# A change to a kernel

A Trainium2 kernel in raw Bass. Each change is traced through the code before it is run; then its result is given, and at the end why.

## The inputs

From the reference program:

~~~python
kernel_name = 'mk_seq_postln_d1_jaxref_r8_59e7ca'
~~~

The reference program's inputs, by name, type and shape:

~~~text
L0_attn_x: float32 [32, 256, 128]
L0_attn_W_in: float32 [512, 128]
L0_attn_conv_w: float32 [256, 1, 4]
L0_attn_conv_b: float32 [256]
L0_attn_W_x: float32 [33, 256]
L0_attn_A_log: float32 [256, 16]
L0_attn_D_param: float32 [256]
L0_attn_W_dt: float32 [256, 1]
L0_attn_b_dt: float32 [256]
L0_attn_W_out: float32 [128, 256]
L0_ffn_w1_w: float32 [512, 128]
L0_ffn_w1_s: float32 [512]
L0_ffn_w2_w: float32 [512, 128]
L0_ffn_w2_s: float32 [512]
L0_ffn_h1_w: float32 [512, 512]
L0_ffn_h1_s: float32 [512]
L0_ffn_h2_w: float32 [512, 512]
L0_ffn_h2_s: float32 [512]
L0_ffn_w3_w: float32 [128, 512]
L0_ffn_w3_s: float32 [128]
~~~

## The kernel

This version passes the check below. Parts that the changes do not touch are left out, as marked.

~~~python
from contextlib import ExitStack
import numpy as np
import concourse.bass as bass
from concourse import mybir
F32 = mybir.dt.float32
ALU = mybir.AluOpType
ACT = mybir.ActivationFunctionType
P = 128
SEQS, SEQ, DM = 32, 256, 128
DI, NS, TAPS = 256, 16, 4
NC = DI // P
HID = 512
NH = HID // P
TB = 512
NT = TB // P
PER = TB // SEQ
NB = SEQS * SEQ // TB
SN, SD = 8, 16
NG = NS // SN
GT = 4
GROUPS = NG * DI // SD // GT
TILES = GROUPS * GT
STEPS = TILES // 2
HALF = STEPS // NC
PARITIES = 2
LOADS = NC * PARITIES
SLOTS = 3
DA_RING = 8
H_PAIRS = 4
P_PAIRS = 4
AHEAD = 6
EPS = 1e-5
CW, CB, DP, WD, BD = 0, 4, 5, 6, 7
CHP = 8
def states_of(k):
    return (0, 0, 1, 1, 1, 1, 0, 0)[k]
def build(nc, xT, xtok, win, wx, chp, alog, cwrow, sel, wout, w1, w2, h1, h2, w3, scales, w3s, ident_in, out):
    with ExitStack() as ctx:
        def sb(name, shape, dt=F32):
            return ctx.enter_context(nc.sbuf_tensor(name, shape, dt))
        def ps(name, shape):
            return ctx.enter_context(nc.psum_tensor(name, shape, F32))
        def sem(name):
            return ctx.enter_context(nc.semaphore(name))
        win_sb = sb("win_sb", [P, 2 * DI])
        wc1 = sb("wc1", [P, TAPS, P])
# ... lines 47 to 53 left out
        chp_sb = sb("chp_sb", [P, NC, CHP])
# ... lines 55 to 59 left out
        mhalf, eps = sb("mhalf", [P, NT]), sb("eps", [P, NT])
        xT_sb = sb("xT_sb", [P, TB])
        xtok_sb = sb("xtok_sb", [P, NT, DM])
        conv = sb("conv", [P, TB])
        xs = sb("xs", [P, 2, NC, TB])
        zs = sb("zs", [P, 2, NC, TB])
        rows = sb("rows", [P, P])
        soft = sb("soft", [P, NC, TB])
        dts = sb("dts", [P, NC, TB])
        xds = sb("xds", [P, NC, TB])
        brep = sb("brep", [P, 2, NG, TB])
        crep = sb("crep", [P, 2, NG, TB])
        dtr = sb("dtr", [P, SLOTS, GT, TB])
        xdr = sb("xdr", [P, SLOTS, GT, TB])
# ... lines 74 to 85 left out
        yo = r2
# ... lines 87 to 90 left out
        scr_rows = nc.dram_tensor("scr_rows", [2, 2 * NS, TB], F32, kind="Internal").ap()
        scr_dt = nc.dram_tensor("scr_dt", [2, NC, PARITIES, SD, GT, TB], F32, kind="Internal").ap()
        scr_xd = nc.dram_tensor("scr_xd", [2, NC, PARITIES, SD, GT, TB], F32, kind="Internal").ap()
        U = [ps(f"U{i}", [P, TB]) for i in range(2)]
        X = ps("X", [P, TB])
        Y = [ps(f"Y{c}", [P, TB]) for c in range(NC)]
        G = [ps(f"G{i}", [P, TB]) for i in range(3)]
# ... lines 98 to 102 left out
        s_dt0, s_xd0 = sem("s_dt0"), sem("s_xd0")
        s_xT, s_xtok = sem("s_xT"), sem("s_xtok")
        s_ip, s_conv0, s_tap, s_c1, s_xs = sem("s_ip"), sem("s_conv0"), sem("s_tap"), sem("s_c1"), sem("s_xs")
        s_z, s_zc, s_zs = sem("s_z"), sem("s_zc"), sem("s_zs")
        s_pr, s_rows, s_store = sem("s_pr"), sem("s_rows"), sem("s_store")
        s_b = [[sem(f"s_b{par}{g}") for g in range(NG)] for par in range(2)]
        s_c = [[sem(f"s_c{par}{g}") for g in range(NG)] for par in range(2)]
        s_dtb, s_pre, s_soft, s_dt, s_xd = sem("s_dtb"), sem("s_pre"), sem("s_soft"), sem("s_dt"), sem("s_xd")
        s_dts = [sem(f"s_dts{c}") for c in range(NC)]
        s_xds = [sem(f"s_xds{c}") for c in range(NC)]
        s_dtr = [sem(f"s_dtr{i}") for i in range(SLOTS)]
        s_xdr = [sem(f"s_xdr{i}") for i in range(SLOTS)]
        s_X, s_start = sem("s_X"), sem("s_start")
        s_dA, s_u, s_h, s_p, s_y = sem("s_dA"), sem("s_u"), sem("s_h"), sem("s_p"), sem("s_y")
        s_gate, s_op = sem("s_gate"), sem("s_op")
# ... lines 118 to 123 left out
        s_r2, s_l2, s_rs2, s_yo, s_out = sem("s_r2"), sem("s_l2"), sem("s_rs2"), sem("s_yo"), sem("s_out")
        def halves(x):
            return x.rearrange("p (s t) -> p s t", s=PER)
        def flat(x):
            return x.rearrange("p a b -> p (a b)")
        def tile_of(x, t):
            return x[:, t * P:(t + 1) * P]
        G0, G1, G2, Y0, Y1 = G[0][:], G[1][:], G[2][:], Y[0][:], Y[1][:]
        BROWS0, BDT0 = U[1][:], G2
        BROWS, BDT = G1, G2
        BZ, BC1 = G2, G1
        BOUT, BX1, BW3 = Y1, Y1, G0
        BGATE = (G2, G1, Y1, G2)
        BUP = (Y1, G2, G1, G0)
        BH1 = (G0, G1, G2, G0)
        BH2 = (G1, G2, G0, G1)
        BLAST = (U[0][:], U[1][:], X[:], Y0)
        def bank_in(b):
            return G0 if b < 2 else Y0
        def rows_of(b, t):
            return scr_rows[b % 2, :, t * P:(t + 1) * P]
        def load_of(k):
            c, i = divmod(k, GROUPS // NC)
            return c, i % PARITIES, i < PARITIES
        def group_no(b, c, e):
            return LOADS * b + PARITIES * c + e
        def slot_of(b, k):
            c, e, _ = load_of(k)
            return group_no(b, c, e) % SLOTS
        def rounds(run):
            for j in range(NB + 2):
                run(j, j < NB, j + 2 < NB, j + 1 < NB, 1 <= j <= NB, j >= 2)
        block = ctx.enter_context(nc.Block())
        @block.sync
        def _(sp):
            def load_xT(b):
                sp.dma_start(xT_sb[:], xT[:, bass.ts(b, TB)]).then_inc(s_xT, 16)
            def store_rows(b, ts):
                for t in ts:
                    sp.dma_start(rows_of(b, t), rows[t * 2 * NS:(t + 1) * 2 * NS, :]).then_inc(s_store, 16)
            def spread_rows(b):
                for g in (0, 1):
                    for o, s_o, at in ((brep, s_b, 0), (crep, s_c, NS)):
                        piece = scr_rows[b % 2, at + g * SN:at + (g + 1) * SN, :]
                        sp.dma_start(o[:, b % 2, g, :], piece.unsqueeze(1).to_broadcast([SN, SD, TB])).then_inc(s_o[b % 2][g], 16)
            def store_steps(b, c, scr, x, s_stored):
                to = scr[b % 2, c].rearrange("e d q t -> q (e d) t")
                sp.dma_start(to, x[:, c, :]).then_inc(s_stored[c], 16)
            def spread_steps(b, c, e, scr, o, s_o):
                slot = group_no(b, c, e) % SLOTS
                piece = scr[b % 2, c, e].rearrange("d q t -> d (q t)")
                sp.dma_start(flat(o[:, slot, :, :]), piece.unsqueeze(0).to_broadcast([SN, SD, GT * TB])).then_inc(s_o[slot], 16)
            load_xT(0)
            sp.dma_start(wc1[:], cwrow.to_broadcast([P, TAPS * P])).then_inc(s_cw, 16)
            sp.dma_start(wx_sb[:], wx.rearrange("(c p) m -> p c m", p=P)).then_inc(s_wx, 16)
            sp.dma_start(ident[:], ident_in).then_inc(s_ident, 16)
            sp.dma_start(sel_sb[:], sel).then_inc(s_sel, 16)
            sp.dma_start(sc_sb[:], scales).then_inc(s_weights, 16)
            sp.dma_start(wout_sb[:], wout.rearrange("(c p) m -> p c m", p=P)).then_inc(s_weights, 16)
            sp.wait_ge(s_rows, 1)
            store_rows(0, range(0, NT, 2))
            sp.wait_ge(s_store, 16 * NT)
            spread_rows(0)
            for c in range(NC):
                for scr, x, s_x, s_stored in ((scr_dt, dts, s_dt, s_dts), (scr_xd, xds, s_xd, s_xds)):
                    sp.wait_ge(s_x, 1 + c)
                    store_steps(0, c, scr, x, s_stored)
                for e in range(PARITIES if c == 0 else 1):
                    sp.wait_ge(s_dts[c], 16)
                    spread_steps(0, c, e, scr_dt, dtr, s_dtr)
                    sp.wait_ge(s_xds[c], 16)
                    spread_steps(0, c, e, scr_xd, xdr, s_xdr)
                if c == 0:
                    sp.wait_ge(s_z, 2)
                    load_xT(1)
            sp.dma_start(w1_sb[:], w1).then_inc(s_weights, 16)
            sp.dma_start(w2_sb[:], w2).then_inc(s_weights, 16)
            sp.dma_start(h1_sb[:], h1.rearrange("(c p) m -> p c m", p=P)).then_inc(s_weights, 16)
# ... lines 202 to 204 left out
            def run(j, scan, intake, front, back, tail):
                I, A, F, T = j + 2, j + 1, j - 1, j - 2
                if scan and j > 0:
                    sp.wait_ge(s_u, TILES * j)
                    spread_steps(j, 1, 0, scr_xd, xdr, s_xdr)
                if scan:
                    sp.wait_ge(s_dA, TILES * j + 3 * GT)
                    spread_steps(j, 1, 1, scr_dt, dtr, s_dtr)
                if intake:
                    sp.wait_ge(s_c1, A + 1)
                    sp.wait_ge(s_z, 2 * A + 2)
                    load_xT(I)
                if scan:
                    if back:
                        sp.wait_ge(s_r1, F + 1)
                    sp.dma_start(xtok_sb[:], xtok[bass.ts(j, TB), :].rearrange("(t p) m -> p t m", p=P)).then_inc(s_xtok, 16)
                    sp.wait_ge(s_u, TILES * j + 3 * GT)
                    spread_steps(j, 1, 1, scr_xd, xdr, s_xdr)
                if front:
                    sp.wait_ge(s_rows, A + 1)
                    store_rows(A, range(NT))
                    sp.wait_ge(s_store, 16 * NT * (A + 1))
                    spread_rows(A)
                if tail:
                    sp.wait_ge(s_yo, T + 1)
                    sp.dma_start(out[bass.ts(T, TB), :].rearrange("(t p) m -> p t m", p=P), yo[:]).then_inc(s_out, 16)
                if front:
                    sp.wait_ge(s_dt, 2 * A + 1)
                    store_steps(A, 0, scr_dt, dts, s_dts)
                    sp.wait_ge(s_xd, 2 * A + 1)
                    store_steps(A, 0, scr_xd, xds, s_xds)
                    sp.wait_ge(s_dts[0], 16 * (A + 1))
                    spread_steps(A, 0, 0, scr_dt, dtr, s_dtr)
                    sp.wait_ge(s_xds[0], 16 * (A + 1))
                    spread_steps(A, 0, 0, scr_xd, xdr, s_xdr)
                    sp.wait_ge(s_dA, TILES * j + 7 * GT)
                    spread_steps(A, 0, 1, scr_dt, dtr, s_dtr)
                    sp.wait_ge(s_dt, 2 * A + 2)
                    store_steps(A, 1, scr_dt, dts, s_dts)
                    sp.wait_ge(s_xd, 2 * A + 2)
                    store_steps(A, 1, scr_xd, xds, s_xds)
                    sp.wait_ge(s_u, TILES * j + 7 * GT)
                    spread_steps(A, 0, 1, scr_xd, xdr, s_xdr)
                    sp.wait_ge(s_dts[1], 16 * (A + 1))
                    sp.wait_ge(s_dA, TILES * A)
                    spread_steps(A, 1, 0, scr_dt, dtr, s_dtr)
                    sp.wait_ge(s_xds[1], 16 * (A + 1))
            rounds(run)
            sp.wait_ge(s_out, 16 * NB)
        @block.gpsimd
        def _(pool):
            def add_dt(b, c):
                pool.wait_ge(s_soft, 2 * b)
                nc.gpsimd.tensor_tensor(dts[:, c, :], dts[:, c, :], soft[:, c, :], ALU.add).then_inc(s_dt, 1)
            def times_dt(b, c):
                pool.wait_ge(s_dt, 2 * b + 1 + c)
                pool.wait_ge(s_xs, 2 * b + 1 + c)
                if b > 0:
                    pool.wait_ge(s_xds[c], 16 * b)
                nc.gpsimd.tensor_tensor(xds[:, c, :], dts[:, c, :], xs[:, b % 2, c, :], ALU.mult).then_inc(s_xd, 1)
            def output_term(b, v):
                g = states_of(v // 2)
                if v in (0, HALF // 2):
                    pool.wait_ge(s_c[b % 2][g], 16 * (b // 2 + 1))
                if v >= P_PAIRS or b > 0:
                    pool.wait_ge(s_y, GROUPS * b + (v - P_PAIRS) // 2 + 1)
                pool.wait_ge(s_h, TILES * b + 2 * v + 2)
                hs, qs = 2 * (v % H_PAIRS), 2 * (v % P_PAIRS)
                nc.gpsimd.tensor_tensor(pb[:, qs:qs + 2, :], hb[:, hs:hs + 2, :],
                                        crep[:, b % 2, g:g + 1, :].to_broadcast([P, 2, TB]), ALU.mult).then_inc(s_p, 1)
            def rsqrt(mv, ve, rs, s_l, s_rs, b):
                pool.wait_ge(s_l, 2 * b + 2)
                nc.gpsimd.tensor_tensor(ve[:], mv[:, :, 1], eps[:], ALU.add).then_inc(s_rs, 1)
                pool.wait_ge(s_rs, 2 * b + 1)
                nc.gpsimd.tensor_tensor(rs[:], ve[:], mhalf[:], ALU.pow).then_inc(s_rs, 1)
            def normalise(o, r, mv, ve, rs, s_l, s_rs, s_cent, s_o, b):
                rsqrt(mv, ve, rs, s_l, s_rs, b)
                nc.gpsimd.tensor_tensor(o[:], r[:], mv[:, :, 0:1].to_broadcast([P, NT, DM]), ALU.subtract).then_inc(s_cent, 1)
                pool.wait_ge(s_rs, 2 * b + 2)
                pool.wait_ge(s_cent, b + 1)
                nc.gpsimd.tensor_tensor(o[:], o[:], rs[:].unsqueeze(2).to_broadcast([P, NT, DM]), ALU.mult).then_inc(s_o, 1)
            nc.gpsimd.memset(mhalf[:], -0.5).then_inc(s_zero, 1)
            nc.gpsimd.memset(eps[:], EPS).then_inc(s_zero, 1)
            pool.wait_ge(s_win, 16)
            pool.wait_ge(s_cw, 16)
            nc.gpsimd.tensor_tensor(wc1[:], wc1[:], win_sb[:, P:DI].unsqueeze(1).to_broadcast([P, TAPS, P]), ALU.mult).then_inc(s_wc1, 1)
            pool.wait_ge(s_soft0, 4)
            pool.wait_ge(s_dt, 1)
            nc.gpsimd.tensor_tensor(dts[:, 1, :], dts[:, 1, :], soft[:, 1, :], ALU.add).then_inc(s_dt, 1)
            pool.wait_ge(s_xd, 1)
            times_dt(0, 1)
            def run(j, scan, intake, front, back, tail):
                I, A, F, T = j + 2, j + 1, j - 1, j - 2
                for v in range(STEPS):
                    if v == 4 and back:
                        rF = r1[:, F % 2, :, :]
                        normalise(rF, rF, mv1, ve1, rs1, s_l1, s_rs1, s_cent1, s_x1, F)
                    if v == 10 and tail:
                        if j == NB + 1:
                            rsqrt(mv2, ve2, rs2, s_l2, s_rs2, T)
                            continue
                        normalise(yo, r2, mv2, ve2, rs2, s_l2, s_rs2, s_cent2, s_yo, T)
                    if v in (7, 8) and back:
                        for m in range(2 * (v - 7), 2 * (v - 7) + 2):
                            pool.wait_ge(s_sg, 4 * F + 1 + m)
                            pool.wait_ge(s_upc, 4 * F + 1 + m)
                            nc.gpsimd.tensor_tensor(hid[:, m, :], hid[:, m, :], up[:, m, :], ALU.mult).then_inc(s_hid, 1)
                    if v == 11 and front:
                        add_dt(A, 0)
                        times_dt(A, 0)
                    if v == 12 and front:
                        add_dt(A, 1)
                    if v == 13 and front:
                        times_dt(A, 1)
                    if scan:
                        output_term(j, v)
            rounds(run)
        @block.scalar
        def _(act):
            def decay(b, u):
                k, q = divmod(u, GT)
                c, e, fresh = load_of(k)
                slot = slot_of(b, k)
                if fresh and q == 0:
                    act.wait_ge(s_dtr[slot], 16 * (group_no(b, c, e) // SLOTS + 1))
                if u >= DA_RING or b > 0:
                    act.wait_ge(s_h, TILES * b + u - DA_RING + 1)
                nc.scalar.activation(halves(dA[:, u % DA_RING, :])[:, :, 1:SEQ], halves(dtr[:, slot, q, :])[:, :, 1:SEQ],
                                     ACT.Exp, scale=negA[:, u:u + 1]).then_inc(s_dA, 1)
            def fill_X(b, i):
                g = i % 2
                if i < 2:
                    act.wait_ge(s_b[b % 2][g], 16 * (b // 2 + 1))
                if b > 0 or i > 0:
                    act.wait_ge(s_u, TILES * b + (0, 2 * GT, 6 * GT)[i])
                nc.scalar.activation(X[:], brep[:, b % 2, g, :], ACT.Copy).then_inc(s_X, 1)
            def conv_first(b):
                act.wait_ge(s_ip, b + 1)
                nc.scalar.activation(conv[:], bank_in(b), ACT.Identity, bias=chp_sb[:, 0, CB:CB + 1],
                                     scale=chp_sb[:, 0, CW + TAPS - 1:CW + TAPS]).then_inc(s_conv0, 1)
            def silu_conv(b, c):
                if c == 0:
                    act.wait_ge(s_tap, 3 * b + 3)
                    last = nc.scalar.activation(xs[:, b % 2, 0, :], conv[:], ACT.Silu)
                else:
                    act.wait_ge(s_c1, b + 1)
                    last = nc.scalar.activation(xs[:, b % 2, 1, :], BC1, ACT.Silu, bias=chp_sb[:, 1, CB:CB + 1])
                last.then_inc(s_xs, 1)
            def copy_z(b, c):
                act.wait_ge(s_z, 2 * b + 1 + c)
                nc.scalar.activation(zs[:, b % 2, c, :], BZ, ACT.Copy).then_inc(s_zc, 1)
            def silu_z(b):
                act.wait_ge(s_zc, 2 * b + 2)
                z = flat(zs[:, b % 2, :, :])
                nc.scalar.activation(z, z, ACT.Silu).then_inc(s_zs, 1)
            def copy_rows(b):
                act.wait_ge(s_pr, b + 1)
                if b > 0:
                    act.wait_ge(s_store, 16 * NT * b)
                nc.scalar.activation(rows[:], (BROWS if b else BROWS0)[:, 0:P], ACT.Copy).then_inc(s_rows, 1)
            def softplus_pre(b):
                act.wait_ge(s_dtb, b + 1)
                for c in range(NC):
                    act.wait_ge(s_dts[c], 16 * b)
                    act.wait_ge(s_xd, 2 * b - 1 + c)
                    for f, o in ((ACT.Abs, soft), (ACT.Relu, dts)):
                        nc.scalar.activation(o[:, c, :], BDT, f, bias=chp_sb[:, c, BD:BD + 1],
                                             scale=chp_sb[:, c, WD:WD + 1]).then_inc(s_pre, 1)
            def softplus_ln(b):
                a = flat(soft)
                act.wait_ge(s_pre, 4 * b)
                nc.scalar.activation(a, a, ACT.Exp, scale=-1.0).then_inc(s_soft, 1)
                act.wait_ge(s_soft, 2 * b - 1)
                nc.scalar.activation(a, a, ACT.Ln, bias=1.0).then_inc(s_soft, 1)
            def softplus_part(c, f):
                o = soft if f == ACT.Abs else dts
                nc.scalar.activation(o[:, c, :], BDT0, f, bias=chp_sb[:, c, BD:BD + 1],
                                     scale=chp_sb[:, c, WD:WD + 1]).then_inc(s_pre0, 1)
            def softplus_rest(c):
                act.wait_ge(s_pre0, 2 * c + 2)
                nc.scalar.activation(soft[:, c, :], soft[:, c, :], ACT.Exp, scale=-1.0).then_inc(s_soft0, 1)
                act.wait_ge(s_soft0, 2 * c + 1)
                nc.scalar.activation(soft[:, c, :], soft[:, c, :], ACT.Ln, bias=1.0).then_inc(s_soft0, 1)
            def gelu(o, kind, banks, s_in, s_done, b, ms):
                for m in ms:
                    act.wait_ge(s_in, 4 * b + 1 + m)
                    nc.scalar.activation(o[:, m, :], banks[m], ACT.Gelu, scale=sc_sb[:, kind, m:m + 1]).then_inc(s_done, 1)
            nc.scalar.dma_start(win_sb[:], win).then_inc(s_win, 16)
            nc.scalar.dma_start(chp_sb[:], chp).then_inc(s_chp, 16)
            nc.scalar.dma_start(negA[:], alog).then_inc(s_alog, 16)
            act.preload_act_table_set("silu_and_others")
            act.wait_ge(s_chp, 16)
            conv_first(0)
            silu_conv(0, 1)
            silu_conv(0, 0)
            act.preload_act_table_set("natural_log_exp_and_others")
            copy_rows(0)
            act.wait_ge(s_rows, 1)
            for t in range(1, NT, 2):
                nc.scalar.dma_start(rows_of(0, t), rows[t * 2 * NS:(t + 1) * 2 * NS, :]).then_inc(s_store, 16)
            act.wait_ge(s_dtb, 1)
            softplus_part(0, ACT.Abs)
# ... lines 407 to 411 left out
            act.wait_ge(s_alog, 16)
            nc.scalar.activation(negA[:], negA[:], ACT.Exp).then_inc(s_aexp, 1)
            act.wait_ge(s_aexp, 1)
            nc.scalar.mul(negA[:], negA[:], -1.0).then_inc(s_aneg, 1)
# ... lines 416 to 422 left out
            def run(j, scan, intake, front, back, tail):
                I, A, F, T = j + 2, j + 1, j - 1, j - 2
                if j == 1:
                    act.wait_ge(s_weights, 16 * 8)
                for v in range(STEPS):
                    for u in (2 * v + AHEAD, 2 * v + AHEAD + 1):
                        if u < TILES and scan:
                            decay(j, u)
                        if u >= TILES and front:
                            decay(A, u - TILES)
                    if v == 3 and scan:
                        fill_X(j, 1)
                    if v == 11 and scan:
                        fill_X(j, 2)
                    if v == 0 and j == 0:
                        conv_first(1)
                    if v == 1 and tail:
                        gelu(g2, 3, BH2, s_h2, s_g2, T, (0, 1))
                    if v == 3 and front:
                        copy_z(A, 0)
                    if v == 4 and tail:
                        gelu(g2, 3, BH2, s_h2, s_g2, T, (2, 3))
                    if v == 5 and front:
                        copy_z(A, 1)
                    if v == 6:
                        if back:
                            act.wait_ge(s_x1t, F + 1)
                            nc.scalar.activation(x1T[:], BX1, ACT.Copy).then_inc(s_x1c, 1)
                        if front:
                            silu_conv(A, 0)
                            silu_conv(A, 1)
                        if j == 0:
                            silu_z(0)
                        for m in range(NH) if back else ():
                            act.wait_ge(s_ga, 4 * F + 1 + m)
                            nc.scalar.activation(hid[:, m, :], BGATE[m], ACT.Silu,
                                                 scale=sc_sb[:, 0, m:m + 1]).then_inc(s_sg, 1)
                            act.wait_ge(s_up, 4 * F + 1 + m)
                            nc.scalar.activation(up[:, m, :], BUP[m], ACT.Copy,
                                                 scale=sc_sb[:, 1, m:m + 1]).then_inc(s_upc, 1)
                        if front:
                            silu_z(A)
                            act.preload_act_table_set("natural_log_exp_and_others")
                    if v == 9 and front:
                        copy_rows(A)
                        softplus_pre(A)
                    if v == 10 and front:
                        softplus_ln(A)
                    if v == 11 and intake:
                        conv_first(I)
                    if v == 12 and back:
                        gelu(g1, 2, BH1, s_h1, s_g1, F, (0, 1))
                    if v == 14 and back:
                        gelu(g1, 2, BH1, s_h1, s_g1, F, (2, 3))
                    if v == 15 and front:
                        fill_X(A, 0)
            rounds(run)
        @block.vector
        def _(dve):
            def taps(b):
                for s in range(1, TAPS):
                    k = TAPS - 1 - s
                    if s == 1:
                        dve.wait_ge(s_conv0, b + 1)
                    else:
                        dve.wait_ge(s_tap, 3 * b + s - 1)
                    acc = halves(conv[:])[:, :, s:SEQ]
                    nc.vector.scalar_tensor_tensor(out=acc, in0=halves(bank_in(b))[:, :, 0:SEQ - s],
                                                   scalar=chp_sb[:, 0, CW + k:CW + k + 1], in1=acc,
                                                   op0=ALU.mult, op1=ALU.add).then_inc(s_tap, 1)
            def gate(b, c):
                dve.wait_ge(s_y, GROUPS * b + GROUPS // NC * (c + 1))
                dve.wait_ge(s_zs, b + 1)
                if b > 0:
                    dve.wait_ge(s_op, b)
                nc.vector.tensor_tensor(gT[:, c, :], Y[c][:], zs[:, b % 2, c, :], ALU.mult).then_inc(s_gate, 1)
            def stats(r, st, mv, s_r, s_l, b):
                dve.wait_ge(s_r, b + 1)
                for t in range(NT):
                    last = nc.vector.bn_stats(st[:, t, :], r[:, t, :])
                last.then_inc(s_l, 1)
                dve.wait_ge(s_l, 2 * b + 1)
                nc.vector.memset(taker[:], 0.0)
                for t in range(NT):
                    last = nc.vector.bn_aggr(mv[:, t, :], st[:, t, :])
                last.then_inc(s_l, 1)
# ... lines 509 to 520 left out
            def run(j, scan, intake, front, back, tail):
                I, A, F, T = j + 2, j + 1, j - 1, j - 2
                for v in range(STEPS):
# ... lines 524 to 576 left out
                    elif v == 5 and tail:
                        dve.wait_ge(s_w3, T + 1)
                        if T > 0:
                            dve.wait_ge(s_out, 16 * T)
                        nc.vector.tensor_tensor(flat(r2[:]), BW3, flat(x1[:, T % 2, :, :]), ALU.add).then_inc(s_r2, 1)
                        stats(r2, st2, mv2, s_r2, s_l2, T)
                    if v == 9 and scan:
# ... lines 584 to 588 left out
        def _(pe):
            def in_proj(b):
                nc.tensor.matmul(bank_in(b), win_sb[:, 0:P], xT_sb[:], start=True, stop=True).then_inc(s_ip, 1)
            def in_conv(b):
                for s in range(TAPS):
                    last = nc.tensor.matmul(halves(BC1)[:, :, s:SEQ], wc1[:, TAPS - 1 - s, :],
                                            halves(xT_sb[:])[:, :, 0:SEQ - s], start=(s == 0), stop=(s == TAPS - 1),
                                            skip_group_check=True)
                last.then_inc(s_c1, 1)
            def z_proj(b, c):
                nc.tensor.matmul(BZ, win_sb[:, DI + c * P:DI + (c + 1) * P], xT_sb[:], start=True, stop=True).then_inc(s_z, 1)
            def rows_proj(b):
                for c in (0, 1) if b else (1, 0):
                    pe.wait_ge(s_xs, (2 * b + 1 + c) if b else 2 - c)
                    for t in range(NT):
                        quarter = slice(t * 2 * NS, (t + 1) * 2 * NS)
                        last = nc.tensor.matmul((BROWS if b else BROWS0)[quarter, 0:P], wx_sb[:, c, 0:2 * NS],
                                                tile_of(xs[:, b % 2, c, :], t), start=(c == (0 if b else 1)),
                                                stop=(c == (1 if b else 0)), skip_group_check=True,
                                                tile_position=(0, t * 2 * NS))
                last.then_inc(s_pr, 1)
            def dt_proj(b):
                for c in range(NC):
                    last = nc.tensor.matmul(BDT if b else BDT0, wx_sb[:, c, 2 * NS:2 * NS + 1].to_broadcast([P, P]),
                                            xs[:, b % 2, c, :], start=(c == 0), stop=(c == NC - 1))
                last.then_inc(s_dtb, 1)
            def start_sum(b, c):
                if b > 0:
                    pe.wait_ge(s_gate, 2 * b - 1 + c)
                pe.wait_ge(s_xs, 2 * b + 1 + c)
                nc.tensor.matmul(Y[c][:], diagD[:, c, :], xs[:, b % 2, c, :], start=True, stop=False,
                                 skip_group_check=True).then_inc(s_start, 1)
            def sum_group(b, k):
                c, e, _ = load_of(k)
                pe.wait_ge(s_p, STEPS * b + 2 * k + 2)
                for q in range(GT):
                    rows32 = slice(q * 2 * SD, (q + 1) * 2 * SD)
                    last = nc.tensor.matmul(Y[c][rows32, :], sel_sb[:, e, :], pb[:, (GT * k + q) % (2 * P_PAIRS), :],
                                            start=False, stop=(k % (GROUPS // NC) == GROUPS // NC - 1),
                                            skip_group_check=True, tile_position=(0, q * 2 * SD))
                last.then_inc(s_y, 1)
            def hidden(to, w, m, x, s_x, s_done, b):
                for k in range(NH):
                    if m == 0:
                        pe.wait_ge(s_x, 4 * b + 1 + k)
                    last = nc.tensor.matmul(to, w[:, k, m * P:(m + 1) * P], x[:, k, :], start=(k == 0), stop=(k == NH - 1))
                last.then_inc(s_done, 1)
            def gate_proj(b, m):
                nc.tensor.matmul(BGATE[m], w1_sb[:, m * P:(m + 1) * P], x1T[:], start=True, stop=True).then_inc(s_ga, 1)
            def up_proj(b, m):
                nc.tensor.matmul(BUP[m], w2_sb[:, m * P:(m + 1) * P], x1T[:], start=True, stop=True).then_inc(s_up, 1)
            def down_last(b):
                pe.wait_ge(s_g2, 4 * b + 4)
                for t in range(NT):
                    for k in range(NH):
                        last = nc.tensor.matmul(BLAST[t][:, 0:P], tile_of(g2[:, k, :], t), w3_sb[:, k, :],
                                                start=(k == 0), stop=(k == NH - 1), skip_group_check=True)
                    last.then_inc(s_w3t, 1)
            def down(b):
                pe.wait_ge(s_w3s, 1)
                pe.wait_ge(s_g2, 4 * b + 4)
                for k in range(NH):
                    for t in range(NT):
                        last = nc.tensor.matmul(tile_of(BW3, t), tile_of(g2[:, k, :], t), w3_sb[:, k, :],
                                                start=(k == 0 and t == 0), stop=(k == NH - 1), skip_group_check=True)
                last.then_inc(s_w3, 1)
            def out_proj(b):
                pe.wait_ge(s_gate, 2 * b + 2)
                for t in range(NT):
                    for c in range(NC):
                        last = nc.tensor.matmul(tile_of(BOUT, t), tile_of(gT[:, c, :], t), wout_sb[:, c, :],
                                                start=(t == 0 and c == 0), stop=(c == NC - 1), skip_group_check=True)
                last.then_inc(s_op, 1)
            def turn_x1(b):
                pe.wait_ge(s_x1, b + 1)
                for t in range(NT):
                    last = nc.tensor.transpose(tile_of(BX1, t), x1[:, b % 2, t, :], ident[:])
                last.then_inc(s_x1t, 1)
# ... lines 667 to 681 left out
            def run(j, scan, intake, front, back, tail):
                I, A, F, T = j + 2, j + 1, j - 1, j - 2
                if j == 1:
                    pe.wait_ge(s_weights, 16 * 8)
                for v in range(STEPS):
# ... lines 687 to 690 left out
                    if v == 0 and j == 0:
                        pe.wait_ge(s_xT, 16 * 2)
                        pe.wait_ge(s_tap, 3)
                        in_proj(1)
                    if v == 0 and tail and j != NB:
                        hidden(BH2[1], h2_sb, 1, g1, s_g1, s_h2, T)
                    if v == 1 and tail and j != NB:
                        hidden(BH2[2], h2_sb, 2, g1, s_g1, s_h2, T)
                    if v == 2 and scan:
                        if j > 0 and front:
                            pe.wait_ge(s_tap, 3 * A + 3)
                        start_sum(j, 0)
                    if v == 2 and front:
                        if tail:
                            pe.wait_ge(s_g2, 4 * T + 2)
                        elif back:
                            pe.wait_ge(s_pre, 4 * j)
                        else:
                            pe.wait_ge(s_zc, 2)
# ... lines 710 to 720 left out
                            down_last(T)
                        else:
                            down(T)
                    if v == 5 and front:
                        if j == 0:
                            pe.wait_ge(s_xs, 2)
                        elif not tail:
                            pe.wait_ge(s_rows, j + 1)
                        in_conv(A)
                    if v == 5 and back:
                        turn_x1(F)
                    if v == 6 and back:
                        pe.wait_ge(s_x1c, F + 1)
                        if front:
                            pe.wait_ge(s_zc, 2 * A + 2)
                        gate_proj(F, 0)
                        up_proj(F, 0)
                        if front:
                            pe.wait_ge(s_xs, 2 * A + 2)
                        gate_proj(F, 1)
                        pe.wait_ge(s_sg, 4 * F + 1)
                        up_proj(F, 1)
                    if v == 7 and back:
# ... lines 744 to 751 left out
                        elif front:
                            pe.wait_ge(s_tap, 3 * A + 3)
                        up_proj(F, 3)
                    if v == 8 and front:
                        if back:
                            pe.wait_ge(s_upc, 4 * F + 3)
                        else:
                            pe.wait_ge(s_xs, 2 * A + 2)
                        rows_proj(A)
                        if back:
                            pe.wait_ge(s_sg, 4 * F + 4)
# ... lines 763 to 772 left out
                    if v == 10 and back:
                        if front:
                            pe.wait_ge(s_rows, A + 1)
                        hidden(BH1[1], h1_sb, 1, hid, s_hid, s_h1, F)
                    if v == 10 and intake:
                        pe.wait_ge(s_xT, 16 * I + 16)
                        pe.wait_ge(s_gate, 2 * j + 1)
                        in_proj(I)
                    if v == 11 and back:
                        if front:
                            pe.wait_ge(s_pre, 4 * A)
                        hidden(BH1[2], h1_sb, 2, hid, s_hid, s_h1, F)
                    if v == 12 and back:
# ... lines 786 to 794 left out
def kernel(L0_attn_x, L0_attn_W_in, L0_attn_conv_w, L0_attn_conv_b, L0_attn_W_x, L0_attn_A_log, L0_attn_D_param,
# ... lines 796 to 799 left out
    def arr(a):
        return np.asarray(a)
    def chan(a, k):
        return arr(a).reshape(NC, P, k).transpose(1, 0, 2)
# ... lines 804 to 824 left out
    for name, a in ins.items():
        arrays[f"{name}_d"] = np.ascontiguousarray(a)
        args[name] = nc.dram_tensor(f"{name}_d", list(a.shape), mybir.dt.from_np(arrays[f"{name}_d"].dtype),
                                    kind="ExternalInput").ap()
    args["out"] = nc.dram_tensor("out_d", [SEQS * SEQ, DM], F32, kind="ExternalOutput").ap()
# ... lines 830 to 833 left out
~~~

## The check

Each version is built for the chip and then run in the instruction-level simulator with its race detector on. The run must end, and the outputs must be finite and agree with the reference within bounds. A version can fail by a data race, a semaphore race, a deadlock, NaN or inf, wrong values, a read of memory that it has not written, or a refusal by the build. The simulator fills memory that was never written with NaN and refuses most reads of bytes that still belong to an earlier tile.

## Change 1, to the kernel above

~~~diff
--- before.py
+++ after.py
@@ -60,7 +60,7 @@
         mhalf, eps = sb("mhalf", [P, NT]), sb("eps", [P, NT])
         xT_sb = sb("xT_sb", [P, TB])
         xtok_sb = sb("xtok_sb", [P, NT, DM])
-        conv = sb("conv", [P, TB])
+        conv = sb("conv", [P, NC, TB])
         xs = sb("xs", [P, 2, NC, TB])
         zs = sb("zs", [P, 2, NC, TB])
         rows = sb("rows", [P, P])
@@ -103,6 +103,7 @@
         s_dt0, s_xd0 = sem("s_dt0"), sem("s_xd0")
         s_xT, s_xtok = sem("s_xT"), sem("s_xtok")
         s_ip, s_conv0, s_tap, s_c1, s_xs = sem("s_ip"), sem("s_conv0"), sem("s_tap"), sem("s_c1"), sem("s_xs")
+        s_conv1 = sem("s_conv1")
         s_z, s_zc, s_zs = sem("s_z"), sem("s_zc"), sem("s_zs")
         s_pr, s_rows, s_store = sem("s_pr"), sem("s_rows"), sem("s_store")
         s_b = [[sem(f"s_b{par}{g}") for g in range(NG)] for par in range(2)]
@@ -131,7 +132,7 @@
         G0, G1, G2, Y0, Y1 = G[0][:], G[1][:], G[2][:], Y[0][:], Y[1][:]
         BROWS0, BDT0 = U[1][:], G2
         BROWS, BDT = G1, G2
-        BZ, BC1 = G2, G1
+        BZ = G2
         BOUT, BX1, BW3 = Y1, Y1, G0
         BGATE = (G2, G1, Y1, G2)
         BUP = (Y1, G2, G1, G0)
@@ -140,6 +141,8 @@
         BLAST = (U[0][:], U[1][:], X[:], Y0)
         def bank_in(b):
             return G0 if b < 2 else Y0
+        def bank_c1(b):
+            return G1 if b < 2 else Y0
         def rows_of(b, t):
             return scr_rows[b % 2, :, t * P:(t + 1) * P]
         def load_of(k):
@@ -161,8 +164,8 @@
             def store_rows(b, ts):
                 for t in ts:
                     sp.dma_start(rows_of(b, t), rows[t * 2 * NS:(t + 1) * 2 * NS, :]).then_inc(s_store, 16)
-            def spread_rows(b):
-                for g in (0, 1):
+            def spread_rows(b, gs):
+                for g in gs:
                     for o, s_o, at in ((brep, s_b, 0), (crep, s_c, NS)):
                         piece = scr_rows[b % 2, at + g * SN:at + (g + 1) * SN, :]
                         sp.dma_start(o[:, b % 2, g, :], piece.unsqueeze(1).to_broadcast([SN, SD, TB])).then_inc(s_o[b % 2][g], 16)
@@ -183,19 +186,28 @@
             sp.wait_ge(s_rows, 1)
             store_rows(0, range(0, NT, 2))
             sp.wait_ge(s_store, 16 * NT)
-            spread_rows(0)
-            for c in range(NC):
-                for scr, x, s_x, s_stored in ((scr_dt, dts, s_dt, s_dts), (scr_xd, xds, s_xd, s_xds)):
-                    sp.wait_ge(s_x, 1 + c)
-                    store_steps(0, c, scr, x, s_stored)
-                for e in range(PARITIES if c == 0 else 1):
-                    sp.wait_ge(s_dts[c], 16)
-                    spread_steps(0, c, e, scr_dt, dtr, s_dtr)
-                    sp.wait_ge(s_xds[c], 16)
-                    spread_steps(0, c, e, scr_xd, xdr, s_xdr)
-                if c == 0:
-                    sp.wait_ge(s_z, 2)
-                    load_xT(1)
+            spread_rows(0, (0,))
+            sp.wait_ge(s_dt, 1)
+            store_steps(0, 0, scr_dt, dts, s_dts)
+            sp.wait_ge(s_xd, 1)
+            store_steps(0, 0, scr_xd, xds, s_xds)
+            sp.wait_ge(s_dts[0], 16)
+            spread_steps(0, 0, 0, scr_dt, dtr, s_dtr)
+            sp.wait_ge(s_xds[0], 16)
+            spread_steps(0, 0, 0, scr_xd, xdr, s_xdr)
+            spread_steps(0, 0, 1, scr_dt, dtr, s_dtr)
+            spread_steps(0, 0, 1, scr_xd, xdr, s_xdr)
+            spread_rows(0, (1,))
+            sp.wait_ge(s_z, 2)
+            load_xT(1)
+            sp.wait_ge(s_dt, 2)
+            store_steps(0, 1, scr_dt, dts, s_dts)
+            sp.wait_ge(s_xd, 2)
+            store_steps(0, 1, scr_xd, xds, s_xds)
+            sp.wait_ge(s_dts[1], 16)
+            spread_steps(0, 1, 0, scr_dt, dtr, s_dtr)
+            sp.wait_ge(s_xds[1], 16)
+            spread_steps(0, 1, 0, scr_xd, xdr, s_xdr)
             sp.dma_start(w1_sb[:], w1).then_inc(s_weights, 16)
             sp.dma_start(w2_sb[:], w2).then_inc(s_weights, 16)
             sp.dma_start(h1_sb[:], h1.rearrange("(c p) m -> p c m", p=P)).then_inc(s_weights, 16)
@@ -223,11 +235,6 @@
                 if front:
                     sp.wait_ge(s_rows, A + 1)
                     store_rows(A, range(NT))
-                    sp.wait_ge(s_store, 16 * NT * (A + 1))
-                    spread_rows(A)
-                if tail:
-                    sp.wait_ge(s_yo, T + 1)
-                    sp.dma_start(out[bass.ts(T, TB), :].rearrange("(t p) m -> p t m", p=P), yo[:]).then_inc(s_out, 16)
                 if front:
                     sp.wait_ge(s_dt, 2 * A + 1)
                     store_steps(A, 0, scr_dt, dts, s_dts)
@@ -237,14 +244,21 @@
                     spread_steps(A, 0, 0, scr_dt, dtr, s_dtr)
                     sp.wait_ge(s_xds[0], 16 * (A + 1))
                     spread_steps(A, 0, 0, scr_xd, xdr, s_xdr)
+                    sp.wait_ge(s_store, 16 * NT * (A + 1))
+                    spread_rows(A, (0,))
                     sp.wait_ge(s_dA, TILES * j + 7 * GT)
                     spread_steps(A, 0, 1, scr_dt, dtr, s_dtr)
+                    spread_rows(A, (1,))
                     sp.wait_ge(s_dt, 2 * A + 2)
                     store_steps(A, 1, scr_dt, dts, s_dts)
+                    sp.wait_ge(s_u, TILES * j + 7 * GT)
+                    spread_steps(A, 0, 1, scr_xd, xdr, s_xdr)
                     sp.wait_ge(s_xd, 2 * A + 2)
                     store_steps(A, 1, scr_xd, xds, s_xds)
-                    sp.wait_ge(s_u, TILES * j + 7 * GT)
-                    spread_steps(A, 0, 1, scr_xd, xdr, s_xdr)
+                if tail:
+                    sp.wait_ge(s_yo, T + 1)
+                    sp.dma_start(out[bass.ts(T, TB), :].rearrange("(t p) m -> p t m", p=P), yo[:]).then_inc(s_out, 16)
+                if front:
                     sp.wait_ge(s_dts[1], 16 * (A + 1))
                     sp.wait_ge(s_dA, TILES * A)
                     spread_steps(A, 1, 0, scr_dt, dtr, s_dtr)
@@ -254,7 +268,7 @@
         @block.gpsimd
         def _(pool):
             def add_dt(b, c):
-                pool.wait_ge(s_soft, 2 * b)
+                pool.wait_ge(s_soft, 4 * b - 4 + 2 * c + 2)
                 nc.gpsimd.tensor_tensor(dts[:, c, :], dts[:, c, :], soft[:, c, :], ALU.add).then_inc(s_dt, 1)
             def times_dt(b, c):
                 pool.wait_ge(s_dt, 2 * b + 1 + c)
@@ -299,7 +313,7 @@
                     if v == 4 and back:
                         rF = r1[:, F % 2, :, :]
                         normalise(rF, rF, mv1, ve1, rs1, s_l1, s_rs1, s_cent1, s_x1, F)
-                    if v == 10 and tail:
+                    if v == 13 and tail:
                         if j == NB + 1:
                             rsqrt(mv2, ve2, rs2, s_l2, s_rs2, T)
                             continue
@@ -309,12 +323,12 @@
                             pool.wait_ge(s_sg, 4 * F + 1 + m)
                             pool.wait_ge(s_upc, 4 * F + 1 + m)
                             nc.gpsimd.tensor_tensor(hid[:, m, :], hid[:, m, :], up[:, m, :], ALU.mult).then_inc(s_hid, 1)
-                    if v == 11 and front:
+                    if v == 9 and front:
                         add_dt(A, 0)
                         times_dt(A, 0)
+                    if v == 11 and front:
+                        add_dt(A, 1)
                     if v == 12 and front:
-                        add_dt(A, 1)
-                    if v == 13 and front:
                         times_dt(A, 1)
                     if scan:
                         output_term(j, v)
@@ -340,16 +354,17 @@
                 nc.scalar.activation(X[:], brep[:, b % 2, g, :], ACT.Copy).then_inc(s_X, 1)
             def conv_first(b):
                 act.wait_ge(s_ip, b + 1)
-                nc.scalar.activation(conv[:], bank_in(b), ACT.Identity, bias=chp_sb[:, 0, CB:CB + 1],
+                nc.scalar.activation(conv[:, 0, :], bank_in(b), ACT.Identity, bias=chp_sb[:, 0, CB:CB + 1],
                                      scale=chp_sb[:, 0, CW + TAPS - 1:CW + TAPS]).then_inc(s_conv0, 1)
+            def copy_conv(b):
+                act.wait_ge(s_c1, b + 1)
+                nc.scalar.activation(conv[:, 1, :], bank_c1(b), ACT.Identity, bias=chp_sb[:, 1, CB:CB + 1]).then_inc(s_conv1, 1)
             def silu_conv(b, c):
                 if c == 0:
                     act.wait_ge(s_tap, 3 * b + 3)
-                    last = nc.scalar.activation(xs[:, b % 2, 0, :], conv[:], ACT.Silu)
                 else:
-                    act.wait_ge(s_c1, b + 1)
-                    last = nc.scalar.activation(xs[:, b % 2, 1, :], BC1, ACT.Silu, bias=chp_sb[:, 1, CB:CB + 1])
-                last.then_inc(s_xs, 1)
+                    act.wait_ge(s_conv1, b + 1)
+                nc.scalar.activation(xs[:, b % 2, c, :], conv[:, c, :], ACT.Silu).then_inc(s_xs, 1)
             def copy_z(b, c):
                 act.wait_ge(s_z, 2 * b + 1 + c)
                 nc.scalar.activation(zs[:, b % 2, c, :], BZ, ACT.Copy).then_inc(s_zc, 1)
@@ -362,20 +377,17 @@
                 if b > 0:
                     act.wait_ge(s_store, 16 * NT * b)
                 nc.scalar.activation(rows[:], (BROWS if b else BROWS0)[:, 0:P], ACT.Copy).then_inc(s_rows, 1)
-            def softplus_pre(b):
+            def softplus(b, c):
                 act.wait_ge(s_dtb, b + 1)
-                for c in range(NC):
-                    act.wait_ge(s_dts[c], 16 * b)
-                    act.wait_ge(s_xd, 2 * b - 1 + c)
-                    for f, o in ((ACT.Abs, soft), (ACT.Relu, dts)):
-                        nc.scalar.activation(o[:, c, :], BDT, f, bias=chp_sb[:, c, BD:BD + 1],
-                                             scale=chp_sb[:, c, WD:WD + 1]).then_inc(s_pre, 1)
-            def softplus_ln(b):
-                a = flat(soft)
-                act.wait_ge(s_pre, 4 * b)
-                nc.scalar.activation(a, a, ACT.Exp, scale=-1.0).then_inc(s_soft, 1)
-                act.wait_ge(s_soft, 2 * b - 1)
-                nc.scalar.activation(a, a, ACT.Ln, bias=1.0).then_inc(s_soft, 1)
+                act.wait_ge(s_dts[c], 16 * b)
+                act.wait_ge(s_xd, 2 * b - 1 + c)
+                for f, o in ((ACT.Abs, soft), (ACT.Relu, dts)):
+                    nc.scalar.activation(o[:, c, :], BDT, f, bias=chp_sb[:, c, BD:BD + 1],
+                                         scale=chp_sb[:, c, WD:WD + 1]).then_inc(s_pre, 1)
+                act.wait_ge(s_pre, 4 * b - 4 + 2 * c + 2)
+                nc.scalar.activation(soft[:, c, :], soft[:, c, :], ACT.Exp, scale=-1.0).then_inc(s_soft, 1)
+                act.wait_ge(s_soft, 4 * b - 4 + 2 * c + 1)
+                nc.scalar.activation(soft[:, c, :], soft[:, c, :], ACT.Ln, bias=1.0).then_inc(s_soft, 1)
             def softplus_part(c, f):
                 o = soft if f == ACT.Abs else dts
                 nc.scalar.activation(o[:, c, :], BDT0, f, bias=chp_sb[:, c, BD:BD + 1],
@@ -395,7 +407,9 @@
             act.preload_act_table_set("silu_and_others")
             act.wait_ge(s_chp, 16)
             conv_first(0)
-            silu_conv(0, 1)
+            act.wait_ge(s_c1, 1)
+            nc.scalar.activation(xs[:, 0, 1, :], bank_c1(0), ACT.Silu, bias=chp_sb[:, 1, CB:CB + 1]).then_inc(s_xs, 1)
+            act.sem_inc(s_conv1, 1)
             silu_conv(0, 0)
             act.preload_act_table_set("natural_log_exp_and_others")
             copy_rows(0)
@@ -425,6 +439,10 @@
                 if j == 1:
                     act.wait_ge(s_weights, 16 * 8)
                 for v in range(STEPS):
+                    if v == 10 and scan:
+                        fill_X(j, 2)
+                    if v == 15 and front:
+                        fill_X(A, 0)
                     for u in (2 * v + AHEAD, 2 * v + AHEAD + 1):
                         if u < TILES and scan:
                             decay(j, u)
@@ -432,27 +450,29 @@
                             decay(A, u - TILES)
                     if v == 3 and scan:
                         fill_X(j, 1)
-                    if v == 11 and scan:
-                        fill_X(j, 2)
                     if v == 0 and j == 0:
                         conv_first(1)
+                    if v == 2 and j == 0:
+                        copy_conv(1)
                     if v == 1 and tail:
                         gelu(g2, 3, BH2, s_h2, s_g2, T, (0, 1))
                     if v == 3 and front:
                         copy_z(A, 0)
                     if v == 4 and tail:
                         gelu(g2, 3, BH2, s_h2, s_g2, T, (2, 3))
+                    if v == 4 and front:
+                        silu_conv(A, 0)
+                        silu_conv(A, 1)
                     if v == 5 and front:
                         copy_z(A, 1)
                     if v == 6:
                         if back:
                             act.wait_ge(s_x1t, F + 1)
                             nc.scalar.activation(x1T[:], BX1, ACT.Copy).then_inc(s_x1c, 1)
-                        if front:
-                            silu_conv(A, 0)
-                            silu_conv(A, 1)
                         if j == 0:
                             silu_z(0)
+                        if front:
+                            silu_z(A)
                         for m in range(NH) if back else ():
                             act.wait_ge(s_ga, 4 * F + 1 + m)
                             nc.scalar.activation(hid[:, m, :], BGATE[m], ACT.Silu,
@@ -461,21 +481,20 @@
                             nc.scalar.activation(up[:, m, :], BUP[m], ACT.Copy,
                                                  scale=sc_sb[:, 1, m:m + 1]).then_inc(s_upc, 1)
                         if front:
-                            silu_z(A)
                             act.preload_act_table_set("natural_log_exp_and_others")
-                    if v == 9 and front:
+                    if v == 7 and front:
                         copy_rows(A)
-                        softplus_pre(A)
-                    if v == 10 and front:
-                        softplus_ln(A)
+                        softplus(A, 0)
+                    if v == 8 and front:
+                        softplus(A, 1)
                     if v == 11 and intake:
                         conv_first(I)
                     if v == 12 and back:
                         gelu(g1, 2, BH1, s_h1, s_g1, F, (0, 1))
                     if v == 14 and back:
                         gelu(g1, 2, BH1, s_h1, s_g1, F, (2, 3))
-                    if v == 15 and front:
-                        fill_X(A, 0)
+                    if v == 15 and intake:
+                        copy_conv(I)
             rounds(run)
         @block.vector
         def _(dve):
@@ -486,7 +505,7 @@
                         dve.wait_ge(s_conv0, b + 1)
                     else:
                         dve.wait_ge(s_tap, 3 * b + s - 1)
-                    acc = halves(conv[:])[:, :, s:SEQ]
+                    acc = halves(conv[:, 0, :])[:, :, s:SEQ]
                     nc.vector.scalar_tensor_tensor(out=acc, in0=halves(bank_in(b))[:, :, 0:SEQ - s],
                                                    scalar=chp_sb[:, 0, CW + k:CW + k + 1], in1=acc,
                                                    op0=ALU.mult, op1=ALU.add).then_inc(s_tap, 1)
@@ -591,7 +610,7 @@
                 nc.tensor.matmul(bank_in(b), win_sb[:, 0:P], xT_sb[:], start=True, stop=True).then_inc(s_ip, 1)
             def in_conv(b):
                 for s in range(TAPS):
-                    last = nc.tensor.matmul(halves(BC1)[:, :, s:SEQ], wc1[:, TAPS - 1 - s, :],
+                    last = nc.tensor.matmul(halves(bank_c1(b))[:, :, s:SEQ], wc1[:, TAPS - 1 - s, :],
                                             halves(xT_sb[:])[:, :, 0:SEQ - s], start=(s == 0), stop=(s == TAPS - 1),
                                             skip_group_check=True)
                 last.then_inc(s_c1, 1)
@@ -692,13 +711,15 @@
                         pe.wait_ge(s_xT, 16 * 2)
                         pe.wait_ge(s_tap, 3)
                         in_proj(1)
+                    if v == 1 and j == 0:
+                        in_conv(1)
                     if v == 0 and tail and j != NB:
                         hidden(BH2[1], h2_sb, 1, g1, s_g1, s_h2, T)
                     if v == 1 and tail and j != NB:
                         hidden(BH2[2], h2_sb, 2, g1, s_g1, s_h2, T)
                     if v == 2 and scan:
                         if j > 0 and front:
-                            pe.wait_ge(s_tap, 3 * A + 3)
+                            pe.wait_ge(s_conv1, A + 1)
                         start_sum(j, 0)
                     if v == 2 and front:
                         if tail:
@@ -721,12 +742,6 @@
                             down_last(T)
                         else:
                             down(T)
-                    if v == 5 and front:
-                        if j == 0:
-                            pe.wait_ge(s_xs, 2)
-                        elif not tail:
-                            pe.wait_ge(s_rows, j + 1)
-                        in_conv(A)
                     if v == 5 and back:
                         turn_x1(F)
                     if v == 6 and back:
@@ -735,8 +750,8 @@
                             pe.wait_ge(s_zc, 2 * A + 2)
                         gate_proj(F, 0)
                         up_proj(F, 0)
-                        if front:
-                            pe.wait_ge(s_xs, 2 * A + 2)
+                        if not tail:
+                            pe.wait_ge(s_rows, j + 1)
                         gate_proj(F, 1)
                         pe.wait_ge(s_sg, 4 * F + 1)
                         up_proj(F, 1)
@@ -756,7 +771,7 @@
                         if back:
                             pe.wait_ge(s_upc, 4 * F + 3)
                         else:
-                            pe.wait_ge(s_xs, 2 * A + 2)
+                            pe.wait_ge(s_conv1, 2)
                         rows_proj(A)
                         if back:
                             pe.wait_ge(s_sg, 4 * F + 4)
@@ -778,6 +793,9 @@
                         pe.wait_ge(s_xT, 16 * I + 16)
                         pe.wait_ge(s_gate, 2 * j + 1)
                         in_proj(I)
+                    if v == 13 and intake:
+                        pe.wait_ge(s_tap, 3 * I + 3)
+                        in_conv(I)
                     if v == 11 and back:
                         if front:
                             pe.wait_ge(s_pre, 4 * A)
~~~

### Trace

1. Hunks, in order.
- `conv` becomes [P, NC, TB], 2 KiB more per partition; new semaphore `s_conv1`.
- `BC1` (G1) becomes `bank_c1(b)`: G1 for b<2, otherwise Y0.
- `spread_rows` is split by g. The sync prologue is unrolled and its round reordered; the store to `out` moves later.
- gpsimd: new `s_soft` counts; `add_dt`/`times_dt` move from v=11..13 to 9, 11, 12; the tail normalise moves from 10 to 13.
- scalar: `copy_conv` is added; `softplus` goes per c at v=7, 8; `silu_conv` moves to v=4; `fill_X(j, 2)` and `fill_X(A, 0)` go before the decays; `act.sem_inc(s_conv1, 1)` is added.
- vector: `acc` on `conv[:, 0, :]`.
- tensor: `in_conv` moves to v=1 (j=0) and v=13 (intake); waits on `s_conv1`, `s_tap` and `s_rows` are moved or replaced.

2. Constants: GROUPS=8, GT=4, TILES=32, STEPS=16, NB=16. SBUF growth is 2 KiB; the total cannot be formed, as several allocations are left out. Parts of kernel and run are left out too, among them the vector engine's placement of `taps` and the placement of `sum_group`, `z_proj` and `dt_proj`.

3. `s_conv1` counts. Block 0 gets 1 from `act.sem_inc`, a sequencer increment that signals no completion. Does a wait rely on it as completion? No wait asks for 1. `silu_conv(0, 1)` is gone, and the first wait is 2, which needs `copy_conv(1)`'s activation as well. Block 2 then gives 3, matching `pe.wait_ge(s_conv1, A + 1)` at j=1, A=2.

4. G1 at j=0. `in_conv(1)` at v=1 has no wait of its own. Its earlier reader is the prologue activation on `bank_c1(0)`, the first `s_xs` increment. In the PE's order `rows_proj(0)` has already waited for `s_xs` 1 and 2, so the read is finished. `in_conv(1)` reads xT(1), and `in_proj(1)` waited for `s_xT` 32 just before. `copy_conv(1)` waits `s_c1` 2. G1 is next written by `rows_proj(1)` at v=8, behind `s_conv1` 2. Closed.

5. Removed waits for G1. At j=1 the v=5 wait on `s_rows` 2 guarded the read of BROWS. It now stands before `gate_proj(F, 1)`, the next G1 writer. For j≥2 G1 held `BH2` outputs; `down` waits `s_g2` 4T+4, so both G1 gelus have read. The dropped `s_xs` 2A+2 guarded a G1 read that no longer exists there, and `rows_proj` keeps its own `s_xs` waits.

6. Y0 for b≥2, traced with j=0, I=2. `in_proj(2)` waits `s_gate` 1, so `gate(0, 0)` has read Y0. `conv_first(2)` reads it, then the taps. `in_conv(2)` waits `s_tap` 9, so all three taps are done. `copy_conv(2)` waits `s_c1` 3. At j=1, v=2, `start_sum(1, 0)` waits `s_conv1` 3 before overwriting. At the last intake, j=13, I=15, and j=14 is still front, so its wait is 16. No two engines touch Y0 unordered. The first matmul of `in_conv` has `start=True`, as the accumulation rule in the Trainium skill's PSUM page has it for the first matmul in a group, and it covers all 256 columns of each half.

7. Could the PE's v=13 wait hang on taps that come later? `conv_first(I)` is at ACT v=11. With the PE stopped at v=13, groups to about k=4 are finished, which lets gpsimd reach v=13 (`(13-4)//2+1` = 5) and the vector engine beyond. Taps issued in round j are reached; their exact place is left out.

8. xT: `load_xT(I)` waits `s_c1` A+1 and `s_z` 2A+2. `in_conv(A)` now precedes both `z_proj(A)`, and all xT(A) readers are covered.

9. `conv[:, 1, :]` and `xs`. `copy_conv(I)` at v=15 follows `silu_conv(A, 1)` at v=4, with the scalar engine's wait for `s_pr` A+1 at v=7 in between, which `rows_proj(A)` raises after its own wait for `s_xs` 2A+2. Does the earlier silu overwrite `xs[A % 2]` while `start_sum(j-1, 1)` still reads? At v=4 the decay u=15 has waited `s_h` 32j+8. Pair 3 reuses hb's slot after gpsimd pair 15 of j-1, which waited `s_y` 8(j-1)+6, past group 4 and so past `start_sum(j-1, 1)`. Closed, given that the unprinted scan guards hb by `s_p`.

10. `s_soft`, b=1: c=0 gives 2, c=1 gives 4; b=2 starts at 6. `add_dt` asks 4b-4+2c+2: 2, 4, 6. `s_pre` counts agree, and 4A still means all BDT reads for the PE.

11. Does ACT at v=7 wait for the PE at v=8 in a cycle? `copy_rows(A)` waits `rows_proj(A)`, which needs `s_upc` 4F+3 from ACT v=6. Decays to u=21 were issued first, so the decays cover pair 10. gpsimd at v=9 holds after pair 8; group 4, which needs pair 9, would naturally come after the PE's v=8. No cycle is visible.

12. Step slots. `spread_steps(A, 0, 0)` fills slot 4A%3, last held by group 4j+1, tiles up to 15. Its guard is indirect: `s_dt` 2A+1 comes from `add_dt`, now at v=9 instead of 11. It follows `output_term(j, 8)`, which waited `s_h` 32j+18, so decay and u of tile 15 are over. `(A, 0, 1)` keeps `s_dA` and `s_u` 32j+28.

13. `fill_X(j, 2)` at v=10 waits `s_u` 24; decays to u=25 are already issued. `fill_X(A, 0)` at v=15 waits 32A; all of round j was issued by v=12. `s_b` for g=0 comes from the sync queue after `s_dt` 2A+1 (gpsimd v=9), with no dependence on ACT v=15. `spread_rows(A, (1,))` sits behind the full `s_store`.

14. Tail: `yo` is normalised at v=13, after `times_dt(A, 1)` at v=12, so the sync queue's `s_xd` 2A+2 is met before it waits on `s_yo`. The next r2 write waits `s_out`. At j=17 `continue` skips the `normalise` call and nothing else, since front and scan are false.

15. Forecast: a pass. The riskiest new access is `in_conv(I)` into Y0, closed by `pe.wait_ge(s_tap, 3 * I + 3)` before it and `pe.wait_ge(s_conv1, A + 1)` after. Remaining doubt lies in the unprinted `taps` placement (a hang) and the SBUF total.

Verdict before the run: it passes the check (chance of passing: 77 in 100).

### Result

The version passed the check.

## Why change 1 passed

A near version failed with a data race:

~~~text
RaceCondition: Single-core race (core 0)
READ(zs) without proper synchronization with prior op WRITE(zs) which is Activation instruction #51, but this READ is only synchronized with Activation instructions through #50.
Prior Instruction I-2275 : ACT Activation wait:S[s_zc]>=2 out=[dt.float32@zs_set:[[2048, 128], [1, 1024]]] in=[dt.float32@zs_set:[[2048, 128], [1, 1024]], 0, 1, 0] func=ActivationFunctionType.Silu  update:S[s_zs]++1
Current Instruction I-4649 : DVE TensorTensor wait:S[s_zs]>=1 out=[dt.float32@gT_set:[[1024, 128], [1, 512]]] in=[dt.float32@Y0_set:[[512, 128], [1, 512]], dt.float32@zs_set:[[2048, 128], [1, 512]]] op=AluOpType.mult  update:S[s_gate]++1
~~~

From that version to this one:

~~~diff
--- before.py
+++ after.py
@@ -470,8 +470,8 @@
                             act.wait_ge(s_x1t, F + 1)
                             nc.scalar.activation(x1T[:], BX1, ACT.Copy).then_inc(s_x1c, 1)
+                        if j == 0:
+                            silu_z(0)
                         if front:
                             silu_z(A)
-                        if j == 0:
-                            silu_z(0)
                         for m in range(NH) if back else ():
                             act.wait_ge(s_ga, 4 * F + 1 + m)
~~~

The easiest place to break is `s_zs`, a count that does not say which block's `zs` is finished. `gate(b, c)` waits `dve.wait_ge(s_zs, b + 1)`, so `gate(0, 0)` needs the first increment to come from `silu_z(0)`. At j=0 both `silu_z(0)` and `silu_z(1)` are issued at v=6 on the scalar queue, and the change moves `silu_z(A)` up beside the other. The lines `if j == 0:` / `silu_z(0)` still come before `if front:` / `silu_z(A)`. The Trainium skill's PSUM page gives the ScalarE queue as strict FIFO, so the first increment is block 0's and the second block 1's.

The near version swaps those two statements. `silu_z(1)` becomes the first increment, and `S[s_zs]>=1` is met while block 0 is not finished. The message names the pair. I-2275 is the Silu with `wait:S[s_zc]>=2`, which is `silu_z(0)` (2b+2 at b=0). I-4649 reads `zs` and `Y0` under `S[s_zs]>=1` and is ordered with Activation instructions only through #50, while the write is #51. The deciding rule comes from the code's counts together with the message. A wrong gate value on a chip is likely for that version, but not run.

Of the other moved accesses, the one that the forecast called riskiest is held by waits: `in_conv(I)` into Y0 stands between `s_tap` 3I+3 and the next `s_conv1` A+1.

The trace in hindsight. The forecast was right. Steps 3 to 6 carried it, by closing G1, Y0 and the `s_conv1` counts. The recounts agree: `s_soft` 2, 4, 6; `s_h` 32j+8 and 32j+18; `s_y` 6; decays to u=21 and u=25.

The gap is an omission: no step names the moved `silu_z(A)` or the `s_zs` order, the very place where the near version fails. Steps 2, 7, 9 and 11 rested partly on left-out lines: the space total, the placement of `taps`, the guard of hb, and the position of the group sums. The pass settles those doubts for the simulator: the build had room, no hang occurred and no race was reported.

To carry over. When a change moves a producer that increments a shared counting semaphore, check that the increments still come in the order the waits' numbers assume, here `silu_z(0)` before `silu_z(1)` for `s_zs`.
